# A change to a kernel

A Trainium2 kernel in raw Bass. Each change is traced through the code before it is run; then its result is given, and at the end why.

## The inputs

The reference program's inputs, by name, type and shape:

~~~text
x: float32 [2, 2048, 640]
ctx_2048: float32 [2, 77, 1024]
fside_Bx4x4_0: float32 [2, 4, 4]
L0_xattn_w_q: float32 [640, 640]
L0_xattn_w_k: float32 [1024, 640]
L0_xattn_w_v: float32 [1024, 640]
L0_xattn_w_k_ip: float32 [1024, 640]
L0_xattn_w_v_ip: float32 [1024, 640]
L0_xattn_w_out: float32 [640, 640]
L0_xattn_b_out: float32 [640]
~~~

## The kernel

This version passes the check below.

~~~python
from contextlib import ExitStack
import concourse.bass as bass
from concourse import mybir
F32 = mybir.dt.float32
F32R = mybir.dt.float32r
ALU = mybir.AluOpType
ACT = mybir.ActivationFunctionType
AX_X = mybir.AxisListType.X
P = 128
BATCH, SEQ, D, C = 2, 2048, 640, 1024
HEADS, DH = 20, 32
DUMMY, IP = 4, 4
TOKENS = 77
TEXT = TOKENS - DUMMY - IP
IMG = DUMMY + IP
IMG_PAD = 32
CTX_COLS = 2 * TEXT + IMG_PAD
BOXES = 4
GRID_W, GRID_H = 64, 32
NEG = -10000.0
SCALE = float(DH) ** -0.5
KD = D // P
KC = C // P
HG = P // DH
GW = HG * TOKENS
HP = 2
PW = GW // HP
PR = P // HP
W = 512
QT = W // P
TILES = SEQ // W
UNITS = BATCH * TILES * KD
PER_TURN = BATCH * KD
AHEAD_Q, AHEAD_S = 2, 1
LATE = KD - 2
BEHIND_OUT = KD
def xattn_kernel(nc, x, ctx, bbox, grid, eye, w_q, w_k, w_v, w_k_ip, w_v_ip, w_out, b_out, out):
    es = ExitStack()
    at = {}
    top = [-(-nc.sbuf_base // 32) * 32]
    def sb(name, shape, dt=F32):
        at[name] = top[0]
        n = 4
        for s in shape[1:]:
            n *= s
        top[0] += -(-n // 32) * 32
        assert top[0] <= nc.sbuf_usable_end, (name, top[0], nc.sbuf_usable_end)
        return nc.alloc_sbuf_tensor_at(name, shape, dt, offset=at[name])
    def over(name, owner, shape, offset=0):
        return nc.alloc_sbuf_tensor_at(name, shape, F32, offset=at[owner] + offset)
    def sem(name):
        return es.enter_context(nc.semaphore(name))
    with es:
        stage = sb("stage", [P, KD, D])
        x_hi = sb("x_hi", [P, BATCH, KD, W], F32R)
        x_lo = sb("x_lo", [P, BATCH, KD, W], F32R)
        wq_hi = sb("wq_hi", [P, KD, D], F32R)
        wq_lo = sb("wq_lo", [P, KD, D], F32R)
        wo_hi = sb("wo_hi", [P, KD, D], F32R)
        wo_lo = sb("wo_lo", [P, KD, D], F32R)
        k_hi = sb("k_hi", [P, BATCH, KD, PW], F32R)
        k_lo = sb("k_lo", [P, BATCH, KD, PW], F32R)
        v = sb("v", [P, BATCH, D])
        q_hi = sb("q_hi", [P, 2, W], F32R)
        q_lo = sb("q_lo", [P, 2, W], F32R)
        prob = sb("prob", [P, 2, HP, QT * PW])
        prob_t = sb("prob_t", [P, HG, W])
        o_hi = sb("o_hi", [P, BATCH, KD, W], F32R)
        o_lo = sb("o_lo", [P, BATCH, KD, W], F32R)
        eye_sb = sb("eye_sb", [P, P + BATCH * IMG])
        ident = eye_sb[:, 0:P]
        fold = eye_sb[:, P:P + BATCH * IMG]
        mask = sb("mask", [P, BATCH, TILES, QT, IMG])
        bias = sb("bias", [P, KD])
        box = sb("box", [P, BATCH, BOXES, 4])
        grid_sb = sb("grid_sb", [P, 1 + TILES * QT])
        text_max = sb("text_max", [P, 2, HP, QT * HP])
        img_max = sb("img_max", [P, 2, QT * HG])
        den = sb("den", [P, 2, 2, QT * HG])
        rden = sb("rden", [P, 2, 2, QT * HG])
        res = sb("res", [P, 2, W])
        half, second = [P, KC // 2, D], KD * W * 4
        wk_raw = over("wk_raw0", "x_hi", half, second), over("wk_raw1", "x_lo", half, second)
        wki_raw = over("wki_raw0", "wo_hi", half), over("wki_raw1", "wo_lo", half)
        wv_raw = over("wv_raw0", "o_hi", half, second), over("wv_raw1", "o_lo", half, second)
        wvi_raw = over("wvi_raw0", "o_hi", half), over("wvi_raw1", "o_lo", half)
        ctx_sb = over("ctx_sb", "res", [P, KC, CTX_COLS])
        img_part = over("img_part", "res", [P, D], KC * CTX_COLS * 4)
        assert at["res"] + (KC * CTX_COLS + D) * 4 <= nc.sbuf_usable_end
        vt = over("vt", "o_hi", [P, BATCH, TOKENS], (KD - 1) * W * 4)
        ps = es.enter_context(nc.psum_tensor("ps", [P, 8, 512], F32))
        Q_BANK, OUT_BANK, T_BANK, O_BANK = 4, 5, 6, 7
        SIDE = 256
        K_PLACES = [(g, 0) for g in range(QT)] + [(O_BANK, SIDE)]
        V_PLACES = [(OUT_BANK, 0)] * KD
        def projected(places, g):
            bank, col = places[g]
            return ps[:, bank, col:col + BATCH * TOKENS].rearrange("p (b n) -> p b n", b=BATCH)
        stage_loaded = [sem(f"stage_loaded{k}") for k in range(KD)]
        stage_hi = sem("stage_hi")
        stage_lo = sem("stage_lo")
        small_loaded = sem("small_loaded")
        ctx_loaded = sem("ctx_loaded")
        raw_loaded = {n: [sem(f"{n}_loaded{h}") for h in range(2)] for n in ("wk", "wki", "wv", "wvi")}
        zeroed = sem("zeroed")
        part_made = sem("part_made")
        part_copied = sem("part_copied")
        mask_step = sem("mask_step")
        kt_made = sem("kt_made")
        k_hi_done = sem("k_hi_done")
        k_lo_done = sem("k_lo_done")
        vt_made = sem("vt_made")
        vt_copied = sem("vt_copied")
        v_made = sem("v_made")
        v_copied = sem("v_copied")
        q_made = sem("q_made")
        q_hi_done = sem("q_hi_done")
        q_lo_done = sem("q_lo_done")
        scores_made = sem("scores_made")
        scores_used = sem("scores_used")
        text_max_done = sem("text_max_done")
        img_max_done = sem("img_max_done")
        shifted = sem("shifted")
        exp_done = sem("exp_done")
        sums_done = sem("sums_done")
        rden_done = sem("rden_done")
        prob_done = sem("prob_done")
        t_made = sem("t_made")
        t_copied = sem("t_copied")
        o_made = sem("o_made")
        o_hi_done = sem("o_hi_done")
        o_lo_done = sem("o_lo_done")
        out_made = sem("out_made")
        res_loaded = [sem(f"res_loaded{k}") for k in range(2)]
        late_loaded = [sem(f"late_loaded{k}") for k in range(LATE)]
        finished = sem("finished")
        stored = [sem(f"stored{k}") for k in range(2)]
        def num(i, c, each=1, plus=0):
            return i * (each * PER_TURN) + (each * c + plus)
        def place(i, c):
            return (c // KD) % BATCH, i + c // PER_TURN, c % KD
        def turns(eng, prologue, step, epilogue):
            prologue()
            for c in range(KD):
                step(0, c)
            with eng.Fori(0, (UNITS - PER_TURN) // PER_TURN) as i:
                for c in range(KD, KD + PER_TURN):
                    step(i, c)
            for c in range(UNITS - KD, UNITS):
                step(0, c)
            epilogue()
        def exists(i, c):
            return not isinstance(i, int) or 0 <= c < UNITS
        def is_early(i, c):
            return isinstance(i, int) and c < KD
        def is_late(i, c):
            return isinstance(i, int) and c >= UNITS - LATE
        def out_tile(i, c):
            if is_late(i, c):
                k = c - (UNITS - LATE)
                return stage[:, k, 0:W], late_loaded[k], 16
            return res[:, c % 2, :], res_loaded[c % 2], i * (16 * PER_TURN // 2) + 16 * (c // 2 + 1)
        G_WQ, G_X0, G_X1, G_WO = range(4)
        def x_group(c):
            return c // KD + 2 if c // KD >= 2 else G_X0 + c // KD
        def stage_jobs(i, c):
            at = c % KD
            if at < 2:
                return [("x", c - at + KD + k) for k in ((0, 1, 2), (3, 4))[at] if exists(i, c - at + KD)]
            if isinstance(i, int) and c in (2, 3):
                return [("w_out", k) for k in ((0, 1, 2), (3, 4))[c - 2]]
            return []
        def load_raw(eng, name, pair, src, halves=(0, 1)):
            for h in halves:
                eng.dma_start(pair[h][:, :, :],
                              src[4 * h:4 * h + 4].rearrange("k p n -> p k n")).then_inc(raw_loaded[name][h], 16)
        block = es.enter_context(nc.Block())
        @block.sync
        def _(sp):
            def load(group, kt, dst_w, src, turn=0):
                job = group * KD + kt
                if group >= 1:
                    sp.wait_ge(stage_lo, turn + job - KD + 1)
                sp.dma_start(stage[:, kt, 0:dst_w], src).then_inc(stage_loaded[kt], 16)
            def residual(i, c):
                tile, loaded, _ = out_tile(i, c)
                if isinstance(i, int) and c < 2:
                    sp.wait_ge(v_made, KD)
                if (not isinstance(i, int) or c >= 2) and not is_late(i, c):
                    sp.wait_ge(stored[c % 2], i * (16 * PER_TURN // 2) + 16 * (c // 2))
                sp.dma_start(tile, x[num(i, c)]).then_inc(loaded, 16)
            def store(i, c):
                sp.wait_ge(finished, num(i, c, 1, 1))
                sp.dma_start(out[num(i, c)], out_tile(i, c)[0]).then_inc(stored[c % 2], 16)
            def prologue():
                sp.dma_start(ctx_sb[:, :, :], ctx).then_inc(ctx_loaded, 16)
                load_raw(sp, "wk", wk_raw, w_k, halves=(0,))
                for kt in range(KD):
                    load(G_WQ, kt, D, w_q[kt])
                sp.dma_start(box[:, :, :, :], bbox).then_inc(small_loaded, 16)
                sp.dma_start(grid_sb[:, :], grid).then_inc(small_loaded, 16)
                sp.dma_start(bias[:, :], b_out).then_inc(small_loaded, 16)
                sp.dma_start(eye_sb[:, :], eye).then_inc(small_loaded, 16)
                load_raw(sp, "wk", wk_raw, w_k, halves=(1,))
                for kt in range(KD):
                    load(G_X0, kt, W, x[kt])
                load_raw(sp, "wki", wki_raw, w_k_ip)
                load_raw(sp, "wv", wv_raw, w_v)
                load_raw(sp, "wvi", wvi_raw, w_v_ip)
            def step(i, c):
                for what, k in stage_jobs(i, c):
                    if what == "x":
                        load(x_group(k), k % KD, W, x[num(i, k)], turn=i * PER_TURN)
                    else:
                        load(G_WO, k, D, w_out[k])
                if exists(i, c - BEHIND_OUT + 1):
                    residual(i, c - BEHIND_OUT + 1)
                if exists(i, c - BEHIND_OUT):
                    store(i, c - BEHIND_OUT)
            def epilogue():
                for c in range(UNITS - KD + 1, UNITS):
                    residual(0, c)
                for c in range(UNITS - KD, UNITS):
                    store(0, c)
                for k in range(2):
                    sp.wait_ge(stored[k], 16 * (UNITS // 2))
            turns(sp, prologue, step, epilogue)
        @block.gpsimd
        def _(pool):
            def low(group, kt, turn, width, raw_chunk, hi, lo):
                job = group * KD + kt
                pool.wait_ge(stage_hi, turn + job + 1)
                nc.gpsimd.tensor_tensor(lo, raw_chunk, hi.bitcast(F32), ALU.subtract).then_inc(stage_lo, 1)
            def x_low(i, c):
                b, _, kt = place(i, c)
                low(x_group(c), kt, i * PER_TURN, W, stage[:, kt, 0:W], x_hi[:, b, kt, :], x_lo[:, b, kt, :])
            def prologue():
                for kt in range(KD):
                    low(G_WQ, kt, 0, D, stage[:, kt, :], wq_hi[:, kt, :], wq_lo[:, kt, :])
            def step(i, c):
                par = c % 2
                pool.wait_ge(rden_done, num(i, c, 1, 1))
                e = prob[:, par, :, :].rearrange("p h (n k) -> p (h n) k", k=TOKENS)
                nc.gpsimd.tensor_tensor(e[:, :, 0:TEXT], e[:, :, 0:TEXT],
                                        rden[:, par, 0, :].unsqueeze(2).to_broadcast([P, QT * HG, TEXT]), ALU.mult)
                nc.gpsimd.tensor_tensor(e[:, :, TEXT:TOKENS], e[:, :, TEXT:TOKENS],
                                        rden[:, par, 1, :].unsqueeze(2).to_broadcast([P, QT * HG, IMG]),
                                        ALU.mult).then_inc(prob_done, 1)
                for what, k in stage_jobs(i, c - 1) if exists(i, c - 1) else []:
                    if what == "x":
                        x_low(i, k)
                    else:
                        low(G_WO, k, 0, D, stage[:, k, :], wo_hi[:, k, :], wo_lo[:, k, :])
            turns(pool, prologue, step, lambda: None)
        @block.scalar
        def _(act):
            def high(group, kt, turn, i16, raw_chunk, hi):
                act.wait_ge(stage_loaded[kt], i16 + 16 * (group + 1))
                nc.scalar.activation(hi, raw_chunk, ACT.Copy).then_inc(stage_hi, 1)
            def x_high(i, c):
                b, _, kt = place(i, c)
                if not isinstance(i, int) or c >= 2 * KD:
                    act.wait_ge(q_made, num(i, (c // KD - 1) * KD))
                high(x_group(c), kt, i * PER_TURN, i * (16 * BATCH), stage[:, kt, 0:W], x_hi[:, b, kt, :])
            def q_high(i, c):
                act.wait_ge(q_made, num(i, c, 1, 1))
                if not isinstance(i, int) or c >= 2:
                    act.wait_ge(scores_made, num(i, c - 2, 1, 1))
                nc.scalar.activation(q_hi[:, c % 2, :], ps[:, Q_BANK, :], ACT.Copy, scale=SCALE).then_inc(q_hi_done, 1)
            def exp(i, c):
                act.wait_ge(shifted, num(i, c, 1, 1))
                nc.scalar.activation(prob[:, c % 2, :, :], prob[:, c % 2, :, :], ACT.Exp).then_inc(exp_done, 1)
            def prologue():
                for kt in range(KD):
                    high(G_WQ, kt, 0, 0, stage[:, kt, :], wq_hi[:, kt, :])
                for kt in range(KD):
                    x_high(0, kt)
                q_high(0, 0)
                copy_part(0)
                act.wait_ge(zeroed, 1)
                for g in range(KD):
                    act.wait_ge(kt_made, g + 1)
                    for j in range(HG):
                        rows = slice(DH * j, DH * j + DH)
                        last = nc.scalar.activation(k_hi[rows, :, g, TOKENS * (j % HP):TOKENS * (j % HP) + TOKENS],
                                                    projected(K_PLACES, g)[rows], ACT.Copy)
                    last.then_inc(k_hi_done, 1)
                q_high(0, 1)
                exp(0, 0)
            def copy_vt(g):
                act.wait_ge(vt_made, g + 1)
                nc.scalar.activation(vt[:, :, :], projected(V_PLACES, g), ACT.Copy).then_inc(vt_copied, 1)
            def copy_v(g):
                act.wait_ge(v_made, g + 1)
                nc.scalar.activation(v[0:TOKENS, :, P * g:P * g + P],
                                     ps[0:TOKENS, OUT_BANK, SIDE:SIDE + BATCH * P].rearrange("p (b n) -> p b n", b=BATCH),
                                     ACT.Copy).then_inc(v_copied, 1)
            def copy_part(n):
                act.wait_ge(part_made, n + 1)
                nc.scalar.activation(img_part[:, 0:512], ps[:, T_BANK, :], ACT.Copy)
                nc.scalar.activation(img_part[:, 512:D], ps[:, O_BANK, 0:D - 512], ACT.Copy).then_inc(part_copied, 1)
            def step(i, c):
                b, t, g = place(i, c)
                if isinstance(i, int) and c == 0:
                    copy_part(1)
                if is_early(i, c):
                    copy_vt(c)
                if exists(i, c + AHEAD_Q) and not is_early(i, c):
                    q_high(i, c + AHEAD_Q)
                for j in range(HG):
                    act.wait_ge(t_made, num(i, c, HG, j + 1))
                    if j == 0 and (not isinstance(i, int) or c >= 1):
                        act.wait_ge(o_made, num(i, c))
                    nc.scalar.activation(prob_t[0:TOKENS, j, :], ps[0:TOKENS, T_BANK + j % 2, :], ACT.Copy).then_inc(t_copied, 1)
                    if j == 1 and is_early(i, c):
                        copy_v(c)
                    if j == is_early(i, c) and exists(i, c + AHEAD_S):
                        exp(i, c + AHEAD_S)
                    if j == 2 and is_early(i, c):
                        q_high(i, c + AHEAD_Q)
                act.wait_ge(o_made, num(i, c, 1, 1))
                if not isinstance(i, int) or c >= 2 * KD:
                    act.wait_ge(out_made, num(i, (c // KD - 1) * KD))
                nc.scalar.activation(o_hi[:, b, g, :], ps[:, O_BANK, :], ACT.Copy).then_inc(o_hi_done, 1)
                for what, k in stage_jobs(i, c):
                    if what == "x":
                        x_high(i, k)
                    else:
                        high(G_WO, k, 0, 0, stage[:, k, :], wo_hi[:, k, :])
            turns(act, prologue, step, lambda: None)
        @block.vector
        def _(dve):
            def q_low(i, c):
                dve.wait_ge(q_hi_done, num(i, c, 1, 1))
                nc.vector.scalar_tensor_tensor(out=q_lo[:, c % 2, :], in0=ps[:, Q_BANK, :], scalar=SCALE,
                                               in1=q_hi[:, c % 2, :].bitcast(F32), op0=ALU.mult,
                                               op1=ALU.subtract).then_inc(q_lo_done, 1)
            def shift_text(i, c):
                b, t, g = place(i, c)
                par = c % 2
                dve.wait_ge(scores_made, num(i, c, 1, 1))
                if not isinstance(i, int) or c >= 2:
                    dve.wait_ge(t_made, num(i, c - 2, HG, HG))
                for h in range(HP):
                    s = ps[:, HP * h:HP * h + HP, 0:2 * PW].rearrange("p a (n k) -> p a n k", k=TOKENS)
                    e = prob[:, par, h, :].rearrange("p (a n k) -> p a n k", a=2, k=TOKENS)
                    top = text_max[:, par, h, :].rearrange("p (a n) -> p a n", a=2)
                    nc.vector.tensor_reduce(top, s[:, :, :, 0:TEXT], AX_X, ALU.max).then_inc(text_max_done, 1)
                    for a in range(2):
                        s2 = s[:, a, :, TEXT:TOKENS].rearrange("p (q h) k -> p q h k", h=HP)
                        e2 = e[:, a, :, TEXT:TOKENS].rearrange("p (q h) k -> p q h k", h=HP)
                        nc.vector.tensor_tensor(e2, s2, mask[:, b, t, 2 * a:2 * a + 2, :].unsqueeze(2).to_broadcast([P, 2, HP, IMG]),
                                                ALU.add)
                    dve.wait_ge(text_max_done, num(i, c, 2, h + 1))
                    last = nc.vector.tensor_tensor(e[:, :, :, 0:TEXT], s[:, :, :, 0:TEXT],
                                                   top.unsqueeze(3).to_broadcast([P, 2, 2 * HP, TEXT]), ALU.subtract)
                last.then_inc(scores_used, 1)
            def shift_img(i, c):
                par = c % 2
                e = prob[:, par, :, :].rearrange("p h (n k) -> p (h n) k", k=TOKENS)[:, :, TEXT:TOKENS]
                m = img_max[:, par, :]
                dve.wait_ge(scores_used, num(i, c, 1, 1))
                nc.vector.tensor_reduce(m, e, AX_X, ALU.max).then_inc(img_max_done, 1)
                dve.wait_ge(img_max_done, num(i, c, 1, 1))
                nc.vector.tensor_tensor(e, e, m.unsqueeze(2).to_broadcast([P, QT * HG, IMG]),
                                        ALU.subtract).then_inc(shifted, 1)
            def sums(i, c):
                par = c % 2
                e = prob[:, par, :, :].rearrange("p h (n k) -> p (h n) k", k=TOKENS)
                dve.wait_ge(exp_done, num(i, c, 1, 1))
                nc.vector.tensor_reduce(den[:, par, 0, :], e[:, :, 0:TEXT], AX_X, ALU.add)
                nc.vector.tensor_reduce(den[:, par, 1, :], e[:, :, TEXT:TOKENS], AX_X, ALU.add).then_inc(sums_done, 1)
                dve.wait_ge(sums_done, num(i, c, 1, 1))
                if not isinstance(i, int) or c >= 2:
                    dve.wait_ge(prob_done, num(i, c - 2, 1, 1))
                nc.vector.reciprocal(rden[:, par, :, :], den[:, par, :, :]).then_inc(rden_done, 1)
            def finish(i, c, bank=OUT_BANK):
                tile, loaded, n = out_tile(i, c)
                dve.wait_ge(out_made, num(i, c, 1, 1))
                dve.wait_ge(loaded, n)
                nc.vector.scalar_tensor_tensor(out=tile, in0=ps[:, bank, :],
                                               scalar=bias[:, c % KD:c % KD + 1], in1=tile,
                                               op0=ALU.add, op1=ALU.add).then_inc(finished, 1)
            def masks():
                steps = [0]
                def then(ins):
                    steps[0] += 1
                    ins.then_inc(mask_step, 1)
                    dve.wait_ge(mask_step, steps[0])
                blocks = [P, TILES * QT, BOXES]
                gx = grid_sb[:, 0:1].unsqueeze(2).to_broadcast(blocks)
                gy = grid_sb[:, 1:].unsqueeze(2).to_broadcast(blocks)
                inside = prob[:, 0, 0, 0:BATCH * TILES * QT * BOXES].rearrange("p (b t m) -> p b t m", b=BATCH, m=BOXES)
                test = prob[:, 0, 1, 0:BATCH * TILES * QT * BOXES].rearrange("p (b t m) -> p b t m", b=BATCH, m=BOXES)
                any_in = prob[:, 1, 0, 0:BATCH * TILES * QT].rearrange("p (b t) -> p b t", b=BATCH)
                dve.wait_ge(small_loaded, 64)
                for b in range(BATCH):
                    edge = [box[:, b, :, k].unsqueeze(1).to_broadcast(blocks) for k in range(4)]
                    then(nc.vector.tensor_tensor(inside[:, b], gx, edge[0], ALU.is_ge))
                    for coord, side, op in ((gx, 2, ALU.is_le), (gy, 1, ALU.is_ge), (gy, 3, ALU.is_le)):
                        then(nc.vector.tensor_tensor(test[:, b], coord, edge[side], op))
                        then(nc.vector.tensor_tensor(inside[:, b], inside[:, b], test[:, b], ALU.mult))
                    m = mask[:, b, :, :, :].rearrange("p t q k -> p (t q) k")
                    then(nc.vector.tensor_scalar(m[:, :, DUMMY:IMG], inside[:, b], -NEG, NEG, ALU.mult, ALU.add))
                    then(nc.vector.tensor_reduce(any_in[:, b], inside[:, b], AX_X, ALU.max))
                    then(nc.vector.tensor_scalar(m[:, :, 0:DUMMY],
                                                 any_in[:, b].unsqueeze(2).to_broadcast([P, TILES * QT, DUMMY]),
                                                 NEG, None, ALU.mult))
            def prologue():
                nc.vector.memset(k_hi[:, :, :, :].bitcast(F32), 0.0)
                nc.vector.memset(k_lo[:, :, :, :].bitcast(F32), 0.0)
                nc.vector.memset(prob_t[64:P, :, :], 0.0)
                nc.vector.memset(v[:, :, :], 0.0).then_inc(zeroed, 1)
                masks()
                dve.wait_ge(stage_lo, KD)
                for kt in range(KD):
                    dve.wait_ge(stage_hi, KD + kt + 1)
                    nc.vector.tensor_tensor(x_lo[:, 0, kt, :], stage[:, kt, 0:W], x_hi[:, 0, kt, :].bitcast(F32),
                                            ALU.subtract).then_inc(stage_lo, 1)
                q_low(0, 0)
                dve.wait_ge(zeroed, 1)
                for g in range(KD):
                    dve.wait_ge(k_hi_done, g + 1)
                    for j in range(HG):
                        rows = slice(DH * j, DH * j + DH)
                        cols = slice(TOKENS * (j % HP), TOKENS * (j % HP) + TOKENS)
                        last = nc.vector.tensor_tensor(
                            k_lo[rows, :, g, cols], projected(K_PLACES, g)[rows],
                            k_hi[rows, :, g, cols].bitcast(F32), ALU.subtract)
                    last.then_inc(k_lo_done, 1)
                q_low(0, 1)
                shift_text(0, 0)
                shift_img(0, 0)
                sums(0, 0)
            def step(i, c):
                if exists(i, c - 1):
                    o_low(i, c - 1)
                if exists(i, c + AHEAD_S):
                    shift_text(i, c + AHEAD_S)
                    shift_img(i, c + AHEAD_S)
                if exists(i, c + AHEAD_Q):
                    q_low(i, c + AHEAD_Q)
                if exists(i, c + AHEAD_S):
                    sums(i, c + AHEAD_S)
                if exists(i, c - BEHIND_OUT):
                    finish(i, c - BEHIND_OUT)
            def o_low(i, c):
                b, t, g = place(i, c)
                dve.wait_ge(o_hi_done, num(i, c, 1, 1))
                nc.vector.tensor_tensor(o_lo[:, b, g, :], ps[:, O_BANK, :], o_hi[:, b, g, :].bitcast(F32),
                                        ALU.subtract).then_inc(o_lo_done, 1)
            def epilogue():
                o_low(0, UNITS - 1)
                for c in range(UNITS - KD, UNITS):
                    finish(0, c, c - (UNITS - KD))
            turns(dve, prologue, step, epilogue)
        @block.tensor
        def _(pe):
            whole = range(3 * KD)
            def three_pass(bank, w_hi, w_lo, m_hi, m_lo, b, g, part):
                cols = slice(P * g, P * g + P)
                steps = [s for kt in range(KD) for s in ((w_hi, m_hi, kt), (w_hi, m_lo, kt), (w_lo, m_hi, kt))]
                for n in part:
                    w, m, kt = steps[n]
                    last = nc.tensor.matmul(ps[:, bank, :], w[:, kt, cols], m[:, b, kt, :],
                                            start=(n == 0), stop=(n == len(steps) - 1))
                return last
            def make_q(i, c, part):
                b, t, g = place(i, c)
                if part[0] == 0:
                    if not isinstance(i, int) or c >= 1:
                        pe.wait_ge(q_lo_done, num(i, c))
                    if g == 0:
                        pe.wait_ge(stage_lo, (i * PER_TURN) + (x_group(c) + 1) * KD)
                last = three_pass(Q_BANK, wq_hi, wq_lo, x_hi, x_lo, b, g, part)
                if part[-1] == 3 * KD - 1:
                    last.then_inc(q_made, 1)
            def make_scores(i, c):
                b, t, g = place(i, c)
                pe.wait_ge(q_lo_done, num(i, c, 1, 1))
                if not isinstance(i, int) or c >= 1:
                    pe.wait_ge(scores_used, num(i, c - 1, 1, 1))
                for q in range(QT):
                    blk = slice(P * q, P * q + P)
                    for n, (m, k) in enumerate(((q_hi, k_hi), (q_hi, k_lo), (q_lo, k_hi))):
                        for h in range(HP):
                            rows = slice(PR * h, PR * h + PR)
                            last = nc.tensor.matmul(ps[:, HP * h + q // 2, PW * (q % 2):PW * (q % 2) + PW],
                                                    m[rows, c % 2, blk], k[rows, b, g, :], start=(n == 0), stop=(n == 2))
                last.then_inc(scores_made, 1)
            def transpose(i, c, j):
                if j == 0:
                    pe.wait_ge(prob_done, num(i, c, 1, 1))
                    if not isinstance(i, int) or c >= 1:
                        pe.wait_ge(t_copied, num(i, c - 1, HG, HG - 1))
                elif j == 1:
                    if not isinstance(i, int) or c >= 1:
                        pe.wait_ge(o_lo_done, num(i, c))
                else:
                    pe.wait_ge(t_copied, num(i, c, HG, j - 1))
                for q in range(QT):
                    last = nc.tensor.transpose(ps[0:TOKENS, T_BANK + j % 2, P * q:P * q + P],
                                               prob[:, c % 2, j // HP, PW * q + TOKENS * (j % HP):PW * q + TOKENS * (j % HP) + TOKENS], ident)
                last.then_inc(t_made, 1)
            def make_o(i, c):
                b, t, g = place(i, c)
                pe.wait_ge(t_copied, num(i, c, HG, HG))
                for j in range(HG):
                    last = nc.tensor.matmul(ps[DH * j:DH * j + DH, O_BANK, :],
                                            v[:, b, P * g + DH * j:P * g + DH * j + DH], prob_t[:, j, :],
                                            start=True, stop=True)
                last.then_inc(o_made, 1)
            def make_out(i, c, part):
                b, t, g = place(i, c)
                if part[0] == 0:
                    if g == 0:
                        pe.wait_ge(o_lo_done, num(i, c, 1, KD))
                        if c // KD % BATCH == 0:
                            pe.wait_ge(stage_lo, (G_WO + 1) * KD)
                    if not isinstance(i, int) or c >= 1:
                        pe.wait_ge(finished, num(i, c))
                last = three_pass(OUT_BANK, wo_hi, wo_lo, o_hi, o_lo, b, g, part)
                if part[-1] == 3 * KD - 1:
                    last.then_inc(out_made, 1)
            def make_last(kt):
                pe.wait_ge(o_lo_done, UNITS - KD + kt + 1)
                for g in range(KD):
                    last = three_pass(g, wo_hi, wo_lo, o_hi, o_lo, BATCH - 1, g, whole[3 * kt:3 * kt + 3])
                    if kt == KD - 1:
                        last.then_inc(out_made, 1)
            def image_part(n, name, raw):
                for kt in range(KC):
                    if kt % 4 == 0:
                        pe.wait_ge(raw_loaded[name][kt // 4], 16)
                    rows = slice(IMG_PAD * (kt % 4), IMG_PAD * (kt % 4) + IMG_PAD)
                    for bank, cols in ((T_BANK, slice(0, 512)), (O_BANK, slice(512, D))):
                        last = nc.tensor.matmul(ps[rows, bank, 0:cols.stop - cols.start],
                                                ctx_sb[:, kt, BATCH * TEXT:CTX_COLS], raw[kt // 4][:, kt % 4, cols],
                                                start=(kt < 4), stop=(kt >= 4))
                last.then_inc(part_made, 1)
            def project_text(places, name, raw, g, half):
                pe.wait_ge(raw_loaded[name][half], 16)
                for kt in range(KC // 2 * half, KC // 2 * (half + 1)):
                    text = ctx_sb[:, kt, 0:BATCH * TEXT].rearrange("p (b n) -> p b n", b=BATCH)
                    nc.tensor.matmul(projected(places, g)[:, :, 0:TEXT], raw[half][:, kt % 4, P * g:P * g + P],
                                     text, start=(kt == 0), stop=(kt == KC - 1))
            def fold_image(places, g, made):
                nc.tensor.matmul(projected(places, g)[:, :, TEXT:TOKENS], img_part[:, P * g:P * g + P],
                                 fold.rearrange("p (b n) -> p b n", b=BATCH), start=True, stop=True).then_inc(made, 1)
            def prologue():
                pe.wait_ge(ctx_loaded, 16)
                for half in range(2):
                    for g in range(KD):
                        project_text(K_PLACES, "wk", wk_raw, g, half)
                make_q(0, 0, whole)
                image_part(0, "wki", wki_raw)
                make_q(0, 1, whole[0:5])
                pe.wait_ge(part_copied, 1)
                pe.wait_ge(small_loaded, 64)
                for g in range(KD):
                    fold_image(K_PLACES, g, kt_made)
                make_q(0, 1, whole[5:15])
                for half in range(2):
                    project_text(V_PLACES, "wv", wv_raw, 0, half)
                pe.wait_ge(k_lo_done, KD)
                make_scores(0, 0)
            def transpose_v(g):
                pe.wait_ge(vt_copied, g + 1)
                for b in range(BATCH):
                    last = nc.tensor.transpose(ps[0:TOKENS, OUT_BANK, SIDE + P * b:SIDE + P * b + P], vt[:, b, :], ident)
                last.then_inc(v_made, 1)
            def early_step(c):
                make_scores(0, c + AHEAD_S)
                if c > 0:
                    project_text(V_PLACES, "wv", wv_raw, c, 1)
                make_q(0, c + AHEAD_Q, whole[0:5])
                if c > 0:
                    fold_image(V_PLACES, c, vt_made)
                make_q(0, c + AHEAD_Q, whole[5:8])
                if c == 0:
                    image_part(1, "wvi", wvi_raw)
                    make_q(0, c + AHEAD_Q, whole[8:12])
                    pe.wait_ge(part_copied, 2)
                    fold_image(V_PLACES, c, vt_made)
                transpose(0, c, 0)
                transpose(0, c, 1)
                transpose_v(c)
                if c > 0:
                    make_q(0, c + AHEAD_Q, whole[8:12])
                transpose(0, c, 2)
                make_q(0, c + AHEAD_Q, whole[12:15])
                transpose(0, c, 3)
                pe.wait_ge(v_copied, c + 1)
                if c + 1 < KD:
                    project_text(V_PLACES, "wv", wv_raw, c + 1, 0)
                make_o(0, c)
            def step(i, c):
                if is_early(i, c):
                    early_step(c)
                    return
                if exists(i, c + AHEAD_S):
                    make_scores(i, c + AHEAD_S)
                if exists(i, c + AHEAD_Q):
                    make_q(i, c + AHEAD_Q, whole)
                if isinstance(i, int) and c == UNITS - 1:
                    pe.wait_ge(scores_used, UNITS)
                    pe.wait_ge(q_lo_done, UNITS)
                    make_last(0)
                    make_last(1)
                for j in range(HG):
                    transpose(i, c, j)
                    if exists(i, c - BEHIND_OUT):
                        make_out(i, c - BEHIND_OUT, whole[max(4 * j - 1, 0):4 * j + 3])
                make_o(i, c)
            def epilogue():
                for kt in range(2, KD):
                    make_last(kt)
            turns(pe, prologue, step, epilogue)
def kernel(x, ctx_2048, fside_Bx4x4_0, L0_xattn_w_q, L0_xattn_w_k, L0_xattn_w_v, L0_xattn_w_k_ip,
           L0_xattn_w_v_ip, L0_xattn_w_out, L0_xattn_b_out):
    import numpy as np
    import concourse.bacc as bacc
    from concourse.bass_utils import run_bass_kernel_spmd
    xs = np.arange(GRID_W, dtype=np.float32) / np.float32(GRID_W - 1)
    ys = np.arange(GRID_H, dtype=np.float32) / np.float32(GRID_H - 1)
    p = np.arange(P)
    blocks = np.arange(TILES * QT)
    grid = np.concatenate([xs[p % GRID_W][:, None], ys[2 * blocks[None, :] + p[:, None] // GRID_W]], axis=1)
    def chunks(w):
        return np.asarray(w).reshape(-1, P, D)
    tokens = np.asarray(ctx_2048).reshape(BATCH, TOKENS, KC, P).transpose(3, 2, 0, 1)
    text = tokens[:, :, :, 0:TEXT].reshape(P, KC, BATCH * TEXT)
    image = tokens[:, :, :, TEXT:].reshape(P, KC, BATCH * IMG)
    arrays = {
        "x": np.asarray(x).reshape(BATCH, TILES, W, KD, P).transpose(1, 0, 3, 4, 2).reshape(UNITS, P, W),
        "ctx": np.concatenate([text, image, np.zeros((P, KC, IMG_PAD - BATCH * IMG), np.float32)], axis=2),
        "bbox": np.broadcast_to(np.asarray(fside_Bx4x4_0)[None], (P, BATCH, BOXES, 4)),
        "grid": grid,
        "eye": np.concatenate([np.eye(P), (p % IMG_PAD)[:, None] == np.arange(BATCH * IMG)], axis=1).astype(np.float32),
        "w_q": chunks(L0_xattn_w_q), "w_k": chunks(L0_xattn_w_k), "w_v": chunks(L0_xattn_w_v),
        "w_k_ip": chunks(L0_xattn_w_k_ip), "w_v_ip": chunks(L0_xattn_w_v_ip), "w_out": chunks(L0_xattn_w_out),
        "b_out": np.asarray(L0_xattn_b_out).reshape(KD, P).T,
    }
    arrays = {k: np.ascontiguousarray(a) for k, a in arrays.items()}
    nc = bacc.Bacc("TRN2", target_bir_lowering=False, num_devices=1)
    args = {k: nc.dram_tensor(f"in_{k}", a.shape, F32, kind="ExternalInput").ap() for k, a in arrays.items()}
    out = nc.dram_tensor("out_tiles", (UNITS, P, W), F32, kind="ExternalOutput").ap()
    xattn_kernel(nc, **args, out=out)
    r = run_bass_kernel_spmd(nc, [{f"in_{k}": a for k, a in arrays.items()}], core_ids=[0])
    got = np.asarray(r.results[0]["out_tiles"])
    return np.ascontiguousarray(got.reshape(TILES, BATCH, KD, P, W).transpose(1, 0, 4, 2, 3).reshape(BATCH, SEQ, D))
~~~

## The check

Each version is built for the chip and then run in the instruction-level simulator with its race detector on. The run must end, and the outputs must be finite and agree with the reference within bounds. A version can fail by a data race, a semaphore race, a deadlock, NaN or inf, wrong values, a read of memory that it has not written, or a refusal by the build. The simulator fills memory that was never written with NaN and refuses most reads of bytes that still belong to an earlier tile.

## Change 1, to the kernel above

~~~diff
--- before.py
+++ after.py
@@ -141,12 +141,7 @@
             return (c // KD) % BATCH, i + c // PER_TURN, c % KD
         def turns(eng, prologue, step, epilogue):
             prologue()
-            for c in range(KD):
-                step(0, c)
-            with eng.Fori(0, (UNITS - PER_TURN) // PER_TURN) as i:
-                for c in range(KD, KD + PER_TURN):
-                    step(i, c)
-            for c in range(UNITS - KD, UNITS):
+            for c in range(UNITS):
                 step(0, c)
             epilogue()
         def exists(i, c):
@@ -308,13 +303,17 @@
                 if exists(i, c + AHEAD_Q) and not is_early(i, c):
                     q_high(i, c + AHEAD_Q)
                 for j in range(HG):
-                    act.wait_ge(t_made, num(i, c, HG, j + 1))
+                    if j % HP == 0:
+                        act.wait_ge(t_made, num(i, c, HP, j // HP + 1))
                     if j == 0 and (not isinstance(i, int) or c >= 1):
                         act.wait_ge(o_made, num(i, c))
-                    nc.scalar.activation(prob_t[0:TOKENS, j, :], ps[0:TOKENS, T_BANK + j % 2, :], ACT.Copy).then_inc(t_copied, 1)
+                    p, half = j // HP, j % HP
+                    nc.scalar.activation(prob_t[0:TOKENS, HP * p:HP * p + HP, :].rearrange("p j (q r) -> p (j q) r", r=P)[:, :, PR * half:PR * half + PR],
+                                         ps[0:TOKENS, T_BANK + half, :].rearrange("p (n r) -> p n r", r=PR),
+                                         ACT.Copy).then_inc(t_copied, 1)
                     if j == 1 and is_early(i, c):
                         copy_v(c)
-                    if j == is_early(i, c) and exists(i, c + AHEAD_S):
+                    if j == 1 and exists(i, c + AHEAD_S):
                         exp(i, c + AHEAD_S)
                     if j == 2 and is_early(i, c):
                         q_high(i, c + AHEAD_Q)
@@ -340,7 +339,7 @@
                 par = c % 2
                 dve.wait_ge(scores_made, num(i, c, 1, 1))
                 if not isinstance(i, int) or c >= 2:
-                    dve.wait_ge(t_made, num(i, c - 2, HG, HG))
+                    dve.wait_ge(t_made, num(i, c - 2, HP, HP))
                 for h in range(HP):
                     s = ps[:, HP * h:HP * h + HP, 0:2 * PW].rearrange("p a (n k) -> p a n k", k=TOKENS)
                     e = prob[:, par, h, :].rearrange("p (a n k) -> p a n k", a=2, k=TOKENS)
@@ -488,19 +487,21 @@
                             last = nc.tensor.matmul(ps[:, HP * h + q // 2, PW * (q % 2):PW * (q % 2) + PW],
                                                     m[rows, c % 2, blk], k[rows, b, g, :], start=(n == 0), stop=(n == 2))
                 last.then_inc(scores_made, 1)
-            def transpose(i, c, j):
-                if j == 0:
+            def transpose_pair(i, c, p):
+                if p == 0:
                     pe.wait_ge(prob_done, num(i, c, 1, 1))
                     if not isinstance(i, int) or c >= 1:
                         pe.wait_ge(t_copied, num(i, c - 1, HG, HG - 1))
-                elif j == 1:
-                    if not isinstance(i, int) or c >= 1:
                         pe.wait_ge(o_lo_done, num(i, c))
                 else:
-                    pe.wait_ge(t_copied, num(i, c, HG, j - 1))
+                    pe.wait_ge(t_copied, num(i, c, HG, HP))
                 for q in range(QT):
-                    last = nc.tensor.transpose(ps[0:TOKENS, T_BANK + j % 2, P * q:P * q + P],
-                                               prob[:, c % 2, j // HP, PW * q + TOKENS * (j % HP):PW * q + TOKENS * (j % HP) + TOKENS], ident)
+                    for j2 in range(HP):
+                        for half in range(HP):
+                            rows = slice(PR * half, PR * half + PR)
+                            src, dst = PW * q + TOKENS * j2, PR * (QT * j2 + q)
+                            last = nc.tensor.transpose(ps[0:TOKENS, T_BANK + half, dst:dst + PR],
+                                                       prob[rows, c % 2, p, src:src + TOKENS], eye_sb[rows, PR * half:PR * half + PR])
                 last.then_inc(t_made, 1)
             def make_o(i, c):
                 b, t, g = place(i, c)
@@ -582,14 +583,12 @@
                     make_q(0, c + AHEAD_Q, whole[8:12])
                     pe.wait_ge(part_copied, 2)
                     fold_image(V_PLACES, c, vt_made)
-                transpose(0, c, 0)
-                transpose(0, c, 1)
+                transpose_pair(0, c, 0)
                 transpose_v(c)
                 if c > 0:
                     make_q(0, c + AHEAD_Q, whole[8:12])
-                transpose(0, c, 2)
                 make_q(0, c + AHEAD_Q, whole[12:15])
-                transpose(0, c, 3)
+                transpose_pair(0, c, 1)
                 pe.wait_ge(v_copied, c + 1)
                 if c + 1 < KD:
                     project_text(V_PLACES, "wv", wv_raw, c + 1, 0)
@@ -607,10 +606,10 @@
                     pe.wait_ge(q_lo_done, UNITS)
                     make_last(0)
                     make_last(1)
-                for j in range(HG):
-                    transpose(i, c, j)
+                for p in range(HP):
+                    transpose_pair(i, c, p)
                     if exists(i, c - BEHIND_OUT):
-                        make_out(i, c - BEHIND_OUT, whole[max(4 * j - 1, 0):4 * j + 3])
+                        make_out(i, c - BEHIND_OUT, whole[8 * p:8 + 7 * p])
                 make_o(i, c)
             def epilogue():
                 for kt in range(2, KD):
~~~

### Trace

1. The diff, hunk by hunk.
- `turns`: `Fori` goes, and every engine runs `for c in range(UNITS): step(0, c)`. It touches each wait count built by `num`, `place`, `x_group` and `out_tile`, and each `isinstance(i, int)` branch.
- ACT `step`: `t_made` is waited for at j = 0 and 2 only. Each copy now takes half of the query rows of two heads, from bank 6 or 7 into `prob_t`. `exp` always follows copy j = 1.
- `shift_text`: the `t_made` count becomes `num(i, c - 2, HP, HP)`.
- PE `transpose` becomes `transpose_pair(i, c, p)`: 16 transposes of 64 rows, into banks 6 and 7, with one `t_made` increment per pair.
- `early_step`: four calls become two, and `make_q` 8:12 and 12:15 become adjacent for c > 0.
- PE `step`: two pairs, with `make_out` parts `whole[8 * p:8 + 7 * p]`.

2. The unrolled counts. UNITS = 2·4·5 = 40 and PER_TURN = 10. The old loop made 3 trips over c = 5..14, so units 5..34. Old `num` at i = 1, c = 10 gave 10 + 10 = 20, and now i = 0, c = 20 gives 20. In `load`, unit 20 had group 4, job 20 + kt and turn 10. Now `x_group(20)` is 4 + 2 = 6, so the job is 30 + kt, the same. `stage_loaded` was 32 + 16·5 = 112 and is now 16·7 = 112. `place(0, 39)` gives b = 1, t = 3, g = 4, within TILES = 4. The counts agree.

3. Do the `isinstance` branches now fire where they did not? `stage_jobs` tests `c in (2, 3)`, which is met once in 0..39, and c = 7 or 8 is not in it. For c = 30 and 31 the x units are 35..39, which exist; at 35 and 36 they start at 40 and are dropped. Pool's `stage_jobs(i, c - 1)` uses the same rule, so load, high and low all process the same jobs.
`c >= 2 * KD` in `x_high` and for `o_hi` drops only waits of value 0 for units 5..9. `is_late` starts at 37, while `step` calls `residual` up to 35 and `finish` and `store` up to 34. Thus the late tiles are still used only from the epilogues.

4. `residual(0, 1)` runs at SP step 5, formerly a register trip. It now waits `v_made >= KD`, which SP already met at step 4 for unit 0. Formerly it waited `stored[1] >= 0`. Unit 2 waits `stored[0] >= 16`, and its store was issued at step 5 before that residual at step 6. No cycle arises.

5. Transpose operands. For half = 1, `rows` is 64:128, the input is `prob[64:128, par, p, src:src + 77]` and the identity is `eye_sb[64:128, 64:128]`, the lower diagonal block, hence a 64×64 identity. Both operands start at partition 64. The result is [77, 64], matching `ps[0:77, 6 + half, dst:dst + 64]`. The largest dst is 64·(4·1 + 3) = 448, ending at 512, exactly one bank. The largest src is 154·3 + 77 = 539, ending at 616 = QT·PW. `make_scores` also takes 64-row operands from rows 0 and 64 with an output that starts at partition 0. The data and identity are both F32, and the PSUM output is 4-byte.

6. Do the two row tiles collide in PSUM? The Trainium skill's PSUM page says that different row tiles must not write one bank at once and that software must prevent it. Here half 0 always writes bank 6 and half 1 always bank 7, so concurrent row tiles keep to separate banks. Within one bank the writes come from one row tile, in program order. The single increment sits on the last transpose, and the TensorE page says matmuls complete in program order, so it covers all 16.

7. Does the copy restore the old layout? The source view has n = 8 blocks of r = 64, with n = 4·j2 + q. The destination `"p j (q r) -> p (j q) r"` has j step 512 and q step 128, and 4·128 = 512, so (j q) merges into 8 blocks of step 128. The slice takes r = 64·half..64·half + 63. Input row 64·half + r of head 2p + j2, block q, lands in `prob_t[:, 2p + j2, 128q + 64·half + r]`, where the full transpose put it. Over j = 0..3 both halves of all four heads are written. The local `half` and `p` in ACT `step` hide outer names, but no other line of that function needs those.

8. Semaphores for one unit. `t_made` rises by 2 per unit: ACT waits 2c + 1 before j = 0 and 2c + 2 before j = 2. For c = 0 that is 1 and 2; for c = 20, 41 and 42; for c = 39, 79 and 80. The total is 80. `shift_text(c)` waits 2(c - 2) + 2, meaning both pairs of unit c - 2, which shares the `prob` parity, are done. No wait on `t_made` still uses HG. `t_copied` stays at four per unit.

9. Reuse of banks 6 and 7. Pair 1 waits `t_copied >= 4c + 2`, so both pair-0 copies are done. Pair 0 of the next unit waits 4(c - 1) + 3 only; could copy j = 3 still be reading bank 7? It also waits `o_lo_done >= c`. That follows `o_hi_done`, which follows `o_made`, and `make_o` waited `t_copied` 4(c - 1) + 4. Both the copy and the reads of O are therefore done. `make_o` itself waits 4c + 4 before it overwrites bank 7. At c = 0 the last users were the K copies, closed by `k_lo_done >= KD`, and `image_part(1)`, closed by `part_copied >= 2`.

10. Reuse of `prob_t`. Before j = 0 ACT waits `o_made >= c`, so the preceding `make_o` has finished with all four heads. Rows 77..127 keep the zeros of the memset of 64:P, and ACT met `zeroed` in its prologue before rows 64..76 are written.

11. Can the order lock? In a steady step PE makes scores c + 1 and q c + 2, then pair 0. ACT does `q_high(c + 2)`, two copies, `exp(c + 1)`, then waits for pair 1. DVE needs only `o_low(c - 1)`, whose inputs come from step c - 1, and scores c + 1 to give `shifted`. Pair 1 needs only the two copies, issued before `exp`. `finish(c - 5)` comes after `sums` on DVE, and PE's first `make_out` part needs the preceding `finish`, from DVE step c - 1. No circle.

12. Early steps. PE goes pair 0, `transpose_v`, the rest of q, then pair 1. ACT does `copy_vt` before the copies, then `copy_v` and `exp` after j = 1, and `q_high(c + 2)` after j = 2. `transpose_v` needs `vt_copied` only, and q c + 2 is complete before pair 1 is issued. DVE's `q_low(c + 2)` follows `q_high`, and `sums` follows that; Pool needs it only for the next unit. For c = 0 parts 8:12 precede `fold_image`, so parts 0:5, 5:8, 8:12, 12:15 keep their order for every c.

13. `make_out` parts: p = 0 gives 0:8 and p = 1 gives 8:15, all 15 matmuls with the first wait at 0 and the increment at 14. At c = 39 `make_last(0)` and `make_last(1)` need `o_lo_done` 36 and 37, reached by then, and write banks 0..4 after `scores_used` and `q_lo_done` reach 40.

14. Weighing: no fault was found. The riskiest new access is pair 0 writing bank 7 while only three copies of the previous unit are named in its `t_copied` wait. It is closed by `pe.wait_ge(o_lo_done, num(i, c))`, now met before the pair. What remains uncertain is whether the builder takes a 64-row fp32 transpose, on which the Trainium skill does not say anything against it. The forecast is that the version passes.

Verdict before the run: it passes the check (chance of passing: 90 in 100).

### Result

The version passed the check. It also gave the right result on a Trainium2 chip.

## Why change 1 passed

A near version failed with a data race:

~~~text
PsumBankConflict: PSUM bank conflict (core 0): PE WRITE(ps) and the earlier PE WRITE(ps) both use PSUM bank 7, partitions 0-31, and nothing orders them: the earlier instruction is PE instruction #178 and engine PE is only synchronized with PE instructions through #171. PSUM collision: two Tensor Engine matmuls from different row tiles (stationary operands at SBUF partitions 64 and 0, tiling mode 64x128) write the same PSUM bank quadrant (partitions 0-76 and 0-76) without ordering. The PE array runs different row tiles of one tiling mode concurrently; on trn2 this is NRT error 1004 (PSUM_COLLISION) at 4 or more fp32 columns per matmul and silently wrong sums at 1-2 columns.
[cut]
~~~

From that version to this one:

~~~diff
--- before.py
+++ after.py
@@ -308,5 +308,8 @@
                     if j == 0 and (not isinstance(i, int) or c >= 1):
                         act.wait_ge(o_made, num(i, c))
-                    nc.scalar.activation(prob_t[0:TOKENS, j, :], ps[0:TOKENS, T_BANK + j % 2, :], ACT.Copy).then_inc(t_copied, 1)
+                    p, half = j // HP, j % HP
+                    nc.scalar.activation(prob_t[0:TOKENS, HP * p:HP * p + HP, :].rearrange("p j (q r) -> p (j q) r", r=P)[:, :, PR * half:PR * half + PR],
+                                         ps[0:TOKENS, T_BANK + half, :].rearrange("p (n r) -> p n r", r=PR),
+                                         ACT.Copy).then_inc(t_copied, 1)
                     if j == 1 and is_early(i, c):
                         copy_v(c)
@@ -494,11 +497,10 @@
                     pe.wait_ge(t_copied, num(i, c, HG, HP))
                 for q in range(QT):
-                    for turn in range(HP):
+                    for j2 in range(HP):
                         for half in range(HP):
-                            j2 = (half + turn) % HP
                             rows = slice(PR * half, PR * half + PR)
-                            cols = PW * q + TOKENS * j2
-                            last = nc.tensor.transpose(ps[0:TOKENS, T_BANK + j2, P * q + PR * half:P * q + PR * half + PR],
-                                                       prob[rows, c % 2, p, cols:cols + TOKENS], eye_sb[rows, PR * half:PR * half + PR])
+                            src, dst = PW * q + TOKENS * j2, PR * (QT * j2 + q)
+                            last = nc.tensor.transpose(ps[0:TOKENS, T_BANK + half, dst:dst + PR],
+                                                       prob[rows, c % 2, p, src:src + TOKENS], eye_sb[rows, PR * half:PR * half + PR])
                 last.then_inc(t_made, 1)
             def make_o(i, c):
~~~

The place most likely to break is `transpose_pair`. It splits each transpose into two 64-row halves, so the stationary operands start at partitions 0 and 64: two row tiles, which the PE array can run at the same time. The deciding rule is on the Trainium skill's PSUM page and in the message alike: different row tiles of one tiling mode must not write one PSUM bank quadrant without ordering.

The line that keeps it is `ps[0:TOKENS, T_BANK + half, dst:dst + PR]`: rows 0:64 write only bank 6, rows 64:128 only bank 7.

The near version wrote to `T_BANK + j2` with `j2 = (half + turn) % HP`. On turn 0, half 1 writes bank 7; on turn 1, half 0 writes bank 7 next. Both belong to the same `q`, and no wait stands between them. The message fits: PE against PE, bank 7, partitions 0-76, operands at 64 and 0. It does not print source lines, so this exact pair is likely.

Choosing the bank by half changes the PSUM layout: a bank now holds one half of two heads. The new ACT copy undoes that, sending column block 4·j2 + q to `prob_t[:, 2p + j2, 128q + 64·half + r]`. Wrong placement there would give wrong values; the passing run and the right chip result show it is sound.

The trace in hindsight. Step 6 decided it: it closes the hazard that the near version hits, by the `T_BANK + half` bank choice. Step 7 closes the layout that follows from it.

Two slips, both harmless. In step 3: "`c >= 2 * KD` in `x_high` and for `o_hi` drops only waits of value 0 for units 5..9". For `o_hi` that is true. For `x_high` nothing is dropped: units 5..9 were already loaded from the integer steps 0 and 1, so the old loop had no wait there. Step 7 says that the local `half` and `p` in ACT `step` hide outer names: only `half` does, because the enclosing kernel function defines no `p`.

Step 14 ranks the reuse of bank 7 across units as riskiest; the near run shows the row tiles were the nearer danger. Its open doubt, whether a 64-row fp32 transpose is accepted, is settled by the build and the chip run.

To carry over. When a full-height PE transpose or matmul is split into row halves that start at different partitions, check that different row tiles of one tiling mode do not write one PSUM bank quadrant without ordering (a wait that covers the earlier write, or an explicit drain), then check that the evacuating copy undoes the layout this forces.
